# A change to a kernel

A Trainium2 kernel in raw Bass. Each change is traced through the code before it is run; then its result is given, and at the end why.

## The inputs

From the reference program:

~~~python
kernel_name = 'mk_prb_d1_jaxref_r4_77c99b'
_drawn_inputs = setup_inputs
def setup_inputs(seed: int=0):
    np.random.seed(seed)
    _w = jnp.asarray
    def _L0_attn_setup():
        import jax, jax.numpy as jnp
        import numpy as np
        B, N, D = (2, 512, 256)
        H, WS = (16, 128)
        DH = D // H
        HALF = WS // 2
        key = jax.random.key(seed)
        ks = jax.random.split(key, 5)
        return {'x': jax.random.normal(ks[0], (B, N, D), dtype=jnp.float32), 'Wqkv': jax.random.normal(ks[1], (D, 3 * D), dtype=jnp.float32) * 0.02, 'bqkv': jax.random.normal(ks[2], (3 * D,), dtype=jnp.float32) * 0.02, 'Wout': jax.random.normal(ks[3], (D, D), dtype=jnp.float32) * 0.02, 'bout': jax.random.normal(ks[4], (D,), dtype=jnp.float32) * 0.02}
    _L0_attn_in = _L0_attn_setup()
    def _L0_ffn_setup():
        import jax, jax.numpy as jnp
        import numpy as np
        NEG_INF = -1e+30
        def _moe_forward(x, router_w, router_b, w1, b1, w2, b2, top_k=2):
            B, S, D = x.shape
            E = router_w.shape[1]
            logits = jnp.einsum('bsd,de->bse', x, router_w) + router_b
            top_vals, top_idx = jax.lax.top_k(logits, top_k)
            keep = jax.nn.one_hot(top_idx, E, dtype=logits.dtype).sum(-2) > 0
            sparse_logits = jnp.where(keep, logits, NEG_INF)
            gating = jax.nn.softmax(sparse_logits, axis=-1)
            xf = x.reshape(-1, D)
            gf = gating.reshape(-1, E)
            h = jax.nn.relu(jnp.einsum('td,edh->eth', xf, w1) + b1[:, None, :])
            y = jnp.einsum('eth,ehd->etd', h, w2) + b2[:, None, :]
            out = jnp.einsum('etd,te->td', y, gf)
            return out.reshape(B, S, D)
        key = jax.random.key(seed)
        ks = jax.random.split(key, 5)
        B, S, D, E, H = (2, 512, 256, 8, 1024)
        scale = 0.02
        return {'x': jax.random.normal(ks[0], (B, S, D), dtype=jnp.float32), 'router_w': jax.random.normal(ks[1], (D, E), dtype=jnp.float32) * scale, 'router_b': jnp.zeros((E,), dtype=jnp.float32), 'w1': jax.random.normal(ks[2], (E, D, H), dtype=jnp.float32) * scale, 'b1': jnp.zeros((E, H), dtype=jnp.float32), 'w2': jax.random.normal(ks[3], (E, H, D), dtype=jnp.float32) * scale, 'b2': jnp.zeros((E, D), dtype=jnp.float32)}
    _L0_ffn_in = _L0_ffn_setup()
    _d = {'L0_attn_x': _L0_attn_in['x'], 'L0_attn_Wqkv': _L0_attn_in['Wqkv'], 'L0_attn_bqkv': _L0_attn_in['bqkv'], 'L0_attn_Wout': _L0_attn_in['Wout'], 'L0_attn_bout': _L0_attn_in['bout'], 'L0_ffn_router_w': _L0_ffn_in['router_w'], 'L0_ffn_router_b': _L0_ffn_in['router_b'], 'L0_ffn_w1': _L0_ffn_in['w1'], 'L0_ffn_b1': _L0_ffn_in['b1'], 'L0_ffn_w2': _L0_ffn_in['w2'], 'L0_ffn_b2': _L0_ffn_in['b2']}
    _x0 = _d['L0_attn_x']
    _d['L0_attn_x'] = jax.random.normal(jax.random.fold_in(jax.random.key(seed), 1), (8, 512, 256), dtype=_x0.dtype)
    del _x0
    return _d
def setup_inputs(seed=0):
    import zlib
    import numpy as np
    out = dict(_drawn_inputs(seed))
    spreads = {'L0_ffn_router_b': (0.0, 0.303), 'L0_ffn_b1': (0.0, 0.537), 'L0_ffn_b2': (0.0, 0.1)}
    factors = {'L0_attn_Wqkv': 6.085, 'L0_attn_bqkv': 7.665, 'L0_attn_Wout': 5.009, 'L0_attn_bout': 2.933}
    for name, (base, spread) in spreads.items():
        noise = np.random.default_rng([zlib.crc32(name.encode()), seed]).standard_normal(out[name].shape)
        drawn = base * np.exp(spread * noise) if base else spread * noise
        out[name] = jnp.asarray(drawn.astype(out[name].dtype))
    for name, factor in factors.items():
        out[name] = (out[name] * factor).astype(out[name].dtype)
    return out
~~~

## The kernel

This version passes the check below. Parts that the changes do not touch are left out, as marked.

~~~python
from contextlib import ExitStack
import concourse.bass as bass
from concourse import mybir
from concourse.alu_op_type import AluOpType as ALU
F32 = mybir.dt.float32
F32R = mybir.dt.float32r
I32 = mybir.dt.int32
U32 = mybir.dt.uint32
ACT = mybir.ActivationFunctionType
AX = mybir.AxisListType.X
P = 128
B, N, D = 8, 512, 256
T = B * N
H, DH = 16, 16
HALF = 64
E, F = 8, 1024
DC = D // P
FC = F // P
TB = N // P
NT = T // P
VT = TB + 1
HC = P // DH
ROWS = 2 * P
STEPS = (2 * T + E * (ROWS - 1)) // ROWS
RING = 3
assert STEPS % RING == 0
# ... lines 27 to 32 stand in the diff
    def __init__(self, inputs):
        self.x, self.Wqkv, self.bqkv, self.bqk_cols = (inputs[n] for n in ("x", "Wqkv", "bqkv", "bqk_cols"))
        self.Wout, self.bout = inputs["Wout"], inputs["bout"]
        self.router_w, self.router_b = inputs["router_w"], inputs["router_b"]
        self.w1, self.b1_cols, self.w2, self.b2 = (inputs[n] for n in ("w1", "b1_cols", "w2", "b2"))
START = 1
def start(eng, sems):
    for sem in sems:
        eng.sem_inc(sem, START)
def norm_project(nc, g):
    with ExitStack() as ctx:
        def sb(name, shape, dt=F32):
            return ctx.enter_context(nc.sbuf_tensor(name, shape, dt))
        by = {"sp": [], "pool": [], "v": [], "act": [], "pe": []}
        def sem(name, engine):
            by[engine].append(ctx.enter_context(nc.semaphore(name)))
            return by[engine][-1]
        ps = ctx.enter_context(nc.psum_tensor("ps_project", [P, 8, 512], F32))
        w_raw = sb("w_raw", [P, DC, 3 * D])
        w_hi = sb("w_hi", [P, DC, 3 * D], F32R)
        w_lo = sb("w_lo", [P, DC, 3 * D], F32R)
        rw_raw = sb("rw_raw", [P, DC, E])
# ... lines 55 to 63 stand in the diff
        root = sb("root", [P, TB])
        rough = sb("rough", [P, TB])
        newton = sb("newton", [P, TB])
# ... lines 67 to 71 left out
        s_whi = sem("s_whi", "act")
        s_wlo = sem("s_wlo", "v")
# ... lines 74 to 83 left out
        s_lo = sem("s_lo", "v")
        s_lg = sem("s_lg", "pe")
# ... lines 86 to 104 stand in the diff
                load(0, 0)
                sp.dma_start(w_raw[:], g.Wqkv.rearrange("(c p) n -> p c n", p=P)).then_inc(s_w, 16)
                sp.dma_start(rw_raw[:], g.router_w.rearrange("(c p) e -> p c e", p=P)).then_inc(s_w, 16)
                sp.dma_start(rb[:], g.router_b.partition_broadcast(P)).then_inc(s_w, 16)
                sp.dma_start(b_qk[:], g.bqk_cols).then_inc(s_w, 16)
                sp.dma_start(b_v[:], g.bqkv[2 * D:3 * D].partition_broadcast(P)).then_inc(s_w, 16)
                sp.wait_ge(s_x, 16 + START)
                load(1, 1)
                with sp.Fori(0, B // 2) as pair:
                    for par in range(2):
                        b = 2 * pair + par
                        sp.wait_ge(s_x, 16 * b + 32 + START)
                        sp.sem_inc(g.tick, 1)
                        sp.wait_ge(s_xn, b + 1 + START)
                        sp.sem_inc(g.tick, 1)
                        load((b + 2) % B, par)
                        sp.wait_ge(s_xnout, 16 * b + START)
# ... lines 122 to 128 stand in the diff
                start(pool, by["pool"])
                pool.memset(g.ident[:], 0.0).then_inc(s_ident, 1)
# ... lines 131 to 136 stand in the diff
                for buf in (xt_hi, xt_lo):
                    for par in range(2):
                        for c in range(DC):
                            v.memset(buf[:, par, c, 0:HALF].bitcast(F32), 0.0).then_inc(s_pad, 1)
                            v.memset(buf[:, par, c, N + HALF:N + 2 * HALF].bitcast(F32), 0.0).then_inc(s_pad, 1)
                def statistics(b, ring):
# ... lines 143 to 147 left out
                    v.sem_inc(g.tick, 1)
# ... lines 149 to 172 left out
                def lo_of_tokens(b, ring):
                    for c in range(DC):
                        v.wait_ge(s_hi, 2 * b + c + 1 + START)
                        v.tensor_tensor(xt_lo[:, ring, c, HALF:HALF + N], ps[:, bank_t[c], :],
                                        xt_hi[:, ring, c, HALF:HALF + N].bitcast(F32),
# ... lines 178 to 185 stand in the diff
                statistics(1, 1)
                with v.Fori(0, B // 2) as pair:
# ... lines 188 to 197 stand in the diff
                        lg_ps = ps[:, bank_l, 0:TB * 2 * E].rearrange("p (t e) -> p t e", t=TB)
                        v.tensor_tensor(lg[:], lg_ps[:, :, E:2 * E],
                                        rb[:].unsqueeze(1).to_broadcast([P, TB, E]), ALU.add
# ... lines 201 to 213 left out
                v.wait_ge(s_vout, 3 * B + START)
            @block.scalar
            def _(act):
# ... lines 217 to 220 left out
                def hi_of_tokens(b, ring):
                    for c in range(DC):
                        act.wait_ge(s_tr, 2 * b + c + 1 + START)
                        act.activation(xt_hi[:, ring, c, HALF:HALF + N], ps[:, bank_t[c], :],
# ... lines 225 to 241 stand in the diff
            def _(pe):
                start(pe, by["pe"])
                pe.wait_ge(s_ident, 2 + START)
                def transpose_tokens(b, ring):
                    pe.wait_ge(s_xn, b + 1 + START)
                    for c in range(DC):
                        for t in range(TB):
                            ins = pe.transpose(ps[:, bank_t[c], t * P:(t + 1) * P],
# ... lines 250 to 256 stand in the diff
                        b = 2 * pair + par
# ... lines 258 to 267 stand in the diff
                                    ins = pe.matmul(ps[:, bank_qk[m % 2], :], w[:, c, m * P:(m + 1) * P],
                                                    xx[:, c, HALF:HALF + N], start=(n == 0), stop=(n == 5))
                                    n += 1
                            ins.then_inc(s_qk, 1)
# ... lines 272 to 293 left out
def route(nc, g):
    with ExitStack() as ctx:
        def sb(name, shape, dt=F32):
            return ctx.enter_context(nc.sbuf_tensor(name, shape, dt))
        by = {"sp": [], "pool": [], "v": [], "act": [], "pe": []}
        def sem(name, engine):
            by[engine].append(ctx.enter_context(nc.semaphore(name)))
            return by[engine][-1]
        ps = ctx.enter_context(nc.psum_tensor("ps_route", [P, 4, 512], F32))
        before = sb("before", [P, P])
# ... lines 304 to 345 left out
        with nc.Block() as block:
# ... lines 347 to 478 left out
            def _(pe):
# ... lines 480 to 484 left out
                pe.matmul(ps[:, 1, 0:NT * E], ones[:], sel, start=True, stop=True).then_inc(s_count, 1)
def attend(nc, g):
    with ExitStack() as ctx:
        def sb(name, shape, dt=F32):
            return ctx.enter_context(nc.sbuf_tensor(name, shape, dt))
        by = {"sp": [], "pool": [], "v": [], "act": [], "pe": []}
        def sem(name, engine):
            by[engine].append(ctx.enter_context(nc.semaphore(name)))
            return by[engine][-1]
        W = 2 * P
        ps = ctx.enter_context(nc.psum_tensor("ps_attend", [P, 8, 512], F32))
        wo_hi = sb("wo_hi", [P, DC, D], F32R)
# ... lines 497 to 510 stand in the diff
        inv = sb("inv", [P, TB, HC, DH])
        inv_t = sb("inv_t", [P, N])
# ... lines 513 to 519 stand in the diff
        s_const = sem("s_const", "pool")
        s_wohi = sem("s_wohi", "act")
        s_wolo = sem("s_wolo", "v")
# ... lines 523 to 535 stand in the diff
        s_low = sem("s_low", "v")
        s_exp = sem("s_exp3", "act")
        s_t = sem("s_t", "pe")
# ... lines 539 to 549 left out
        s_done = sem("s_done", "v")
# ... lines 551 to 553 left out
        s_sent = [[ctx.enter_context(nc.semaphore(f"s_sent{r}{j}")) for j in range(2)] for r in range(2)]
# ... lines 555 to 560 stand in the diff
            begin = max(0, HALF - P * i)
            end = min(W, N + HALF - P * i)
# ... lines 563 to 611 stand in the diff
                batch(B - 1, False, True)
                sp.wait_ge(s_rows, 16 + START)
                sp.wait_ge(s_out, 16 * B + START)
                sp.wait_ge(s_wload, 32 * (E - 1) + START)
            @block.gpsimd
# ... lines 617 to 641 stand in the diff
                            pool.wait_ge(s_sent[n % 2][j], 16 * (HC * b + n // 2 - LAG // 2))
                            pool.sem_inc(g.tick, 1)
                    if n == LAG:
                        if not first:
                            for j in range(2):
                                pool.wait_ge(s_sent[1][j], 16 * HC * b)
                                pool.sem_inc(g.tick, 1)
# ... lines 649 to 654 left out
                        pool.sem_inc(g.tick, 1)
                    for j in range(2):
                        at = 2 * ((n - LAG) % heads) + j
                        pool.indirect_dma_start(
# ... lines 659 to 665 stand in the diff
                            pool.wait_ge(s_vlo, 2 * b + n // HC + 1 + START)
                            pool.sem_inc(g.tick, 1)
                        if not (first and n < 2):
                            pool.wait_ge(s_pv, m - 1 + START)
                            pool.sem_inc(g.tick, 1)
                        old = DH * ((j - 2) % HC)
                        pool.memset(v_m[:, ring, :, :, old:old + DH].rearrange("p h t d -> p (h t) d").bitcast(F32), 0.0)
                        pool.tensor_copy(v_m[:, ring, :, :, DH * j:DH * (j + 1)].rearrange("p h t d -> p (h t) d"),
                                         v_s[:, :, :, DH * j:DH * (j + 1)].rearrange("p h t d -> p (h t) d")
# ... lines 675 to 686 stand in the diff
                        if 9 <= n < 9 + TB:
                            ins = pool.tensor_tensor(xb[:, n - 9], xb[:, n - 9], b_o[:], ALU.add)
                        if n == 8 + TB:
                            ins.then_inc(s_biased, 1)
                each_batch(pool, batch)
                for n in range(LAG):
                    send(B, n)
# ... lines 694 to 718 stand in the diff
                    if not fresh:
                        v.wait_ge(s_t, 2 * m - 2 + START)
                        v.sem_inc(g.tick, 1)
                    for i in range(TB):
                        f, l, _ = window(i)
                        bank = bank_s[ring][i // 2]
                        ins = v.tensor_tensor_reduce(
                            out=wt[:, ring, i, f:l], in0=ps[:, bank, W * (i % 2) + f:W * (i % 2) + l],
                            in1=band[:, f:l], scale=1.0, scalar=FAR, op0=ALU.add, op1=ALU.min,
                            accum_out=low[:, ring, i:i + 1])
                        if i % 2:
                            ins.then_inc(s_low, 1)
# ... lines 731 to 736 left out
                def invert(b, c):
# ... lines 738 to 741 left out
                    v.tensor_copy(inv[:], inv_s[:].unsqueeze(3).to_broadcast([P, TB, HC, DH])).then_inc(s_inv, 1)
                def normalise(u):
                    v.wait_ge(s_pv, HC * (u + 1) + START)
                    v.wait_ge(s_invs, u + 1 + START)
                    v.tensor_tensor(inv_t[:], ps[:, bank_o, :], inv_t[:], ALU.mult).then_inc(s_a, 1)
                def lo_of_output(u, c):
                    v.wait_ge(s_ahi, u + 1 + START)
                    v.tensor_tensor(a_lo[:, c], inv_t[:], a_hi[:, c].bitcast(F32), ALU.subtract).then_inc(s_alo, 1)
                def add_projected(b, h, bank=bank_m):
                    v.wait_ge(s_biased, b + 1 + START)
# ... lines 752 to 773 stand in the diff
                            lo_of_output(2 * b + n // HC - 1, (n // HC - 1) % DC)
                        if first and n == 3:
                            v.wait_ge(s_wohi, 1 + START)
                            v.tensor_tensor(wo_lo[:], wo_raw, wo_hi[:].bitcast(F32), ALU.subtract
                                            ).then_inc(s_wolo, 1)
                        if n in (3, 5) and not first:
                            add_projected(b - 1, (n - 3) // 2)
                        if n % HC == HC - 1:
                            invert(b, n // HC)
# ... lines 783 to 785 left out
                add_projected(B - 1, 0)
                add_projected(B - 1, 1, bank_t[0])
# ... lines 788 to 805 stand in the diff
                        act.wait_ge(s_vm, heads * b + k + START)
                        act.sem_inc(g.tick, 1)
                    act.activation(v_s[:, 0], g.v_chunk(src, c), ACT.Copy).then_inc(s_vhi, 1)
                def exponentials(b, k, half):
                    m, c, j, ring = heads * b + k, k // HC % DC, k % HC, k % 2
                    if j == 0 and half == 0 and k:
                        act.wait_ge(s_inv, 2 * b + k // HC - 1 + START)
                    act.wait_ge(s_low, 2 * m + half + 1 + START)
                    for i in (2 * half, 2 * half + 1):
                        f, l, _ = window(i)
                        ins = act.activation(wt[:, ring, i, f:l], wt[:, ring, i, f:l], ACT.Exp,
                                             bias=low[:, ring, i:i + 1], scale=-1.0,
                                             accum_out=total[:, c, i, j:j + 1])
                    if half:
                        ins.then_inc(s_exp, 1)
                def hi_of_weights(b, k, fresh):
# ... lines 822 to 824 left out
                    for h in range(2):
                        act.wait_ge(s_t, 2 * m + h + 1 + START)
                        act.activation(pt[:, k % 2, 0, h], ps[:, bank_t[h], :], ACT.Copy).then_inc(s_phi, 1)
                def inverse_out(u, fresh):
# ... lines 829 to 831 left out
                    act.activation(inv_t[:], ps[:, bank_m, :], ACT.Copy).then_inc(s_invs, 1)
                def hi_of_output(u, c, fresh):
                    act.wait_ge(s_a, u + 1 + START)
# ... lines 835 to 863 stand in the diff
                hi_of_output(2 * B - 1, DC - 1, False)
            @block.tensor
# ... lines 866 to 883 stand in the diff
                    pe.wait_ge(s_exp, m + 1 + START)
                    for i in range(TB):
                        if i % 2 == 0 and not fresh:
                            pe.wait_ge(s_plo, 2 * m + i // 2 - 1 + START)
                        for h in range(2):
                            at = (2 * i + h) % TB
                            ins = pe.transpose(ps[:, bank_t[i // 2], at * P:(at + 1) * P],
                                               wt[:, ring, i, h * P:(h + 1) * P], g.ident[:])
                        if i % 2:
                            ins.then_inc(s_t, 1)
                def weighted_values(b, k):
                    m, j, ring = heads * b + k, k % HC, k % 2
# ... lines 896 to 916 left out
                def project(b, h, bank=bank_m):
                    pe.wait_ge(s_wolo, 1 + START)
                    pe.wait_ge(s_alo, 2 * b + 2 + START)
                    if bank == bank_m:
                        pe.wait_ge(s_done, 2 * b + h + START)
# ... lines 922 to 928 left out
                                k += 1
# ... lines 930 to 943 stand in the diff
                            project(b - 1, (n - 2) // 2)
                each_batch(pe, batch)
# ... lines 946 to 949 left out
def experts(nc, g):
    with ExitStack() as ctx:
        def sb(name, shape, dt=F32):
            return ctx.enter_context(nc.sbuf_tensor(name, shape, dt))
        by = {"sp": [], "pool": [], "v": [], "act": [], "pe": []}
        def sem(name, engine):
            by[engine].append(ctx.enter_context(nc.semaphore(name)))
            return by[engine][-1]
        def dma_sem(name):
            return ctx.enter_context(nc.semaphore(name))
        ps = ctx.enter_context(nc.psum_tensor("ps_experts", [P, 8, 512], F32))
# ... lines 961 to 1004 left out
        with nc.Block() as block:
# ... lines 1006 to 1109 left out
            def _(act):
# ... lines 1111 to 1131 left out
                def gated_bias(s, e):
# ... lines 1133 to 1135 left out
                    for h in range(2):
                        ins = act.activation(gated_b2[:, h], b2[:, ds(e, 1), :], ACT.Copy,
                                             scale=g.rows[:, ds(2 * s + h, 1), 1])
                    ins.then_inc(s_gated, 1)
                first = expert_of(act, 0)
# ... lines 1141 to 1206 left out
def build(nc, g):
    with ExitStack() as ctx:
# ... lines 1209 to 1219 stand in the diff
        g.logits = g.entry_at[:].bitcast(F32)
# ... lines 1221 to 1245 stand in the diff
    arrays = {name.split("_", 2)[2]: np.ascontiguousarray(a) for name, a in inputs.items()}
    arrays["bqk_cols"] = np.ascontiguousarray(arrays["bqkv"][:2 * D].reshape(2 * DC, P).T)
    arrays["b1_cols"] = np.ascontiguousarray(arrays["b1"].reshape(E * FC, P).T)
    return arrays
def kernel(**inputs):
# ... lines 1251 to 1254 left out
    g = Shared({
        name: nc.dram_tensor(f"in_{name}", a.shape, mybir.dt.from_np(a.dtype), kind="ExternalInput").ap()
# ... lines 1257 to 1261 left out
~~~

## The check

Each version is built for the chip and then run in the instruction-level simulator with its race detector on. The run must end, and the outputs must be finite and agree with the reference within bounds. A version can fail by a data race, a semaphore race, a deadlock, NaN or inf, wrong values, a read of memory that it has not written, or a refusal by the build. The simulator fills memory that was never written with NaN and refuses most reads of bytes that still belong to an earlier tile.

## Change 1, to the kernel above

~~~diff
--- before.py
+++ after.py
@@ -27,6 +27,9 @@
 SLOTS = STEPS * ROWS
 HT = SLOTS // P
 EPS = 1e-5
+GP = 2
+QK_SPLIT = 4 * 2 * DC * N
+SCALE = -DH ** -0.5
 FAR = 3.0e38
 ds = bass.ds
 class Shared:
@@ -55,9 +58,10 @@
         rw = sb("rw", [P, DC, 2 * E], F32R)
         rb = sb("rb", [P, E])
         b_qk = sb("b_qk", [P, 2 * DC])
+        b_s = sb("b_qk_scaled", [P, 2 * DC])
         b_v = sb("b_v", [P, D])
-        x = sb("x_in", [P, 2, TB, D])
-        xn = sb("xn", [P, 2, TB, D])
+        x = g.pool[:, QK_SPLIT:QK_SPLIT + 2 * TB * D].rearrange("p (r t d) -> p r t d", r=2, t=TB)
+        xn = g.pool[:, QK_SPLIT + 2 * TB * D:QK_SPLIT + 4 * TB * D].rearrange("p (r t d) -> p r t d", r=2, t=TB)
         stats = sb("stats", [P, TB, 6])
         mv = sb("mv", [P, TB, 2])
         var = sb("var", [P, TB])
@@ -86,19 +90,24 @@
         s_lglo = sem("s_lglo", "v")
         s_lgout = sem("s_lgout", "v")
         s_qk = sem("s_qk", "pe")
-        s_qout = sem("s_qout", "act")
-        s_kout = sem("s_kout", "v")
+        s_qkhi = sem("s_qkhi", "act")
+        s_bq = sem("s_bq", "act")
+        s_qklo = sem("s_qklo", "v")
+        s_qkstore = sem("s_qkstore", "sp")
         s_v = sem("s_v", "pe")
         s_vout = sem("s_vout", "v")
         s_pad = sem("s_pad", "v")
         bank_t, bank_l, bank_qk, bank_v = (0, 1), 2, (3, 4), (5, 6, 7)
         v_banks = [(0, 1), (2, 3), (4,)]
+        qk_hi = g.pool[:, 0:2 * 2 * DC * N].rearrange("p (r m n) -> p r m n", r=2, m=2 * DC)
+        qk_lo = g.pool[:, 2 * 2 * DC * N:4 * 2 * DC * N].rearrange("p (r m n) -> p r m n", r=2, m=2 * DC)
         x_rows = g.x.rearrange("b (t p) d -> b p t d", p=P)
         xn_rows = g.xn_dram.rearrange("(b t p) d -> b p t d", t=TB, p=P)
         with nc.Block() as block:
             @block.sync
             def _(sp):
                 start(sp, by["sp"])
+                sp.sem_inc(s_qkstore, 64)
                 def load(b, par):
                     sp.dma_start(x[:, par], x_rows[ds(b, 1)].rearrange("b p t d -> (b p) t d")
                                  ).then_inc(s_x, 16)
@@ -122,7 +131,15 @@
                         sp.sem_inc(g.tick, 1)
                         sp.dma_start(xn_rows[ds(b, 1)].rearrange("b p t d -> (b p) t d"),
                                      xn[:, par]).then_inc(s_xnout, 16)
+                        for half in range(2):
+                            m = slice(half * DC, (half + 1) * DC)
+                            sp.wait_ge(s_qklo, 4 * b + DC * half + DC + START)
+                            sp.sem_inc(g.tick, 1)
+                            for split, of in ((g.hi_dram, qk_hi), (g.lo_dram, qk_lo)):
+                                sp.dma_start(split[ds(b, 1), m].rearrange("b m p n -> (b p) m n"),
+                                             of[:, par, m]).then_inc(s_qkstore, 16)
                 sp.wait_ge(s_xnout, 16 * B + START)
+                sp.wait_ge(s_qkstore, 64 * B + 64 + START)
                 sp.wait_ge(s_x, 16 * (B + 2) + START)
             @block.gpsimd
             def _(pool):
@@ -131,6 +148,8 @@
                 pool.wait_ge(s_ident, 1 + START)
                 pool.affine_select(out=g.ident[:], in_=g.ident[:], compare_op=ALU.not_equal, fill=1.0,
                                    base=0, pattern=[[-1, P]], channel_multiplier=1).then_inc(s_ident, 1)
+                pool.memset(g.q_st[:].rearrange("p r a h n -> p (r a h n)").bitcast(F32), 0.0)
+                pool.memset(g.k_st[:].rearrange("p r a n -> p (r a n)").bitcast(F32), 0.0)
             @block.vector
             def _(v):
                 start(v, by["v"])
@@ -178,8 +197,13 @@
                                         ALU.subtract).then_inc(s_lo, 1)
                 statistics(0, 0)
                 norm(0, 0, True)
-                v.wait_ge(s_whi, 2 + START)
-                v.tensor_tensor(w_lo[:], w_raw[:], w_hi[:].bitcast(F32), ALU.subtract).then_inc(s_wlo, 1)
+                v.wait_ge(s_whi, 3 + START)
+                v.wait_ge(s_bq, 2 + START)
+                v.scalar_tensor_tensor(out=w_lo[:, :, 0:D], in0=w_raw[:, :, 0:D], scalar=SCALE,
+                                       in1=w_hi[:, :, 0:D].bitcast(F32), op0=ALU.mult, op1=ALU.subtract
+                                       ).then_inc(s_wlo, 1)
+                v.tensor_tensor(w_lo[:, :, D:3 * D], w_raw[:, :, D:3 * D], w_hi[:, :, D:3 * D].bitcast(F32),
+                                ALU.subtract).then_inc(s_wlo, 1)
                 v.tensor_tensor(rw[:, :, E:2 * E], rw_raw[:], rw[:, :, 0:E].bitcast(F32),
                                 ALU.subtract).then_inc(s_wlo, 1)
                 lo_of_tokens(0, 0)
@@ -188,10 +212,11 @@
                     for par in range(2):
                         b = 2 * pair + par
                         norm(b + 1, 1 - par)
-                        for m in (2, 3):
-                            v.wait_ge(s_qk, 4 * b + m + 1 + START)
-                            v.tensor_scalar(g.k_of(b, m - 2), ps[:, bank_qk[m % 2], :], b_qk[:, m:m + 1],
-                                            None, ALU.add).then_inc(s_kout, 1)
+                        for m in range(2 * DC):
+                            v.wait_ge(s_qkhi, 4 * b + m + 1 + START)
+                            v.scalar_tensor_tensor(out=qk_lo[:, par, m].bitcast(F32R), in0=ps[:, bank_qk[m % 2], :],
+                                                   scalar=b_s[:, m:m + 1], in1=qk_hi[:, par, m],
+                                                   op0=ALU.add, op1=ALU.subtract).then_inc(s_qklo, 1)
                         statistics(b + 2, par)
                         lo_of_tokens(b + 1, 1 - par)
                         v.wait_ge(s_lg, b + 1 + START)
@@ -225,17 +250,24 @@
                                        ACT.Copy).then_inc(s_hi, 1)
                 variance_root(0)
                 act.wait_ge(s_w, 80 + START)
-                act.activation(w_hi[:], w_raw[:], ACT.Copy).then_inc(s_whi, 1)
+                act.activation(w_hi[:, :, 0:D], w_raw[:, :, 0:D], ACT.Copy, scale=SCALE).then_inc(s_whi, 1)
+                act.activation(w_hi[:, :, D:3 * D], w_raw[:, :, D:3 * D], ACT.Copy).then_inc(s_whi, 1)
+                act.activation(b_s[:, 0:DC], b_qk[:, 0:DC], ACT.Copy, scale=SCALE).then_inc(s_bq, 1)
+                act.activation(b_s[:, DC:2 * DC], b_qk[:, DC:2 * DC], ACT.Copy).then_inc(s_bq, 1)
                 act.activation(rw[:, :, 0:E], rw_raw[:], ACT.Copy).then_inc(s_whi, 1)
                 hi_of_tokens(0, 0)
                 variance_root(1)
+                act.wait_ge(s_bq, 2 + START)
                 with act.Fori(0, B // 2) as pair:
                     for par in range(2):
                         b = 2 * pair + par
-                        for m in (0, 1):
+                        for m in range(2 * DC):
                             act.wait_ge(s_qk, 4 * b + m + 1 + START)
-                            act.activation(g.q_of(b, m), ps[:, bank_qk[m % 2], :], ACT.Identity,
-                                           bias=b_qk[:, m:m + 1]).then_inc(s_qout, 1)
+                            if m == 0:
+                                act.wait_ge(s_qkstore, 64 * b + START)
+                                act.sem_inc(g.tick, 1)
+                            act.activation(qk_hi[:, par, m].bitcast(F32R), ps[:, bank_qk[m % 2], :], ACT.Identity,
+                                           bias=b_s[:, m:m + 1]).then_inc(s_qkhi, 1)
                         hi_of_tokens(b + 1, 1 - par)
                         variance_root(b + 2)
             @block.tensor
@@ -250,7 +282,7 @@
                                                xn[:, ring, t, c * P:(c + 1) * P], g.ident[:])
                         ins.then_inc(s_tr, 1)
                 transpose_tokens(0, 0)
-                pe.wait_ge(s_wlo, 2 + START)
+                pe.wait_ge(s_wlo, 3 + START)
                 pe.wait_ge(s_pad, 16 + START)
                 with pe.Fori(0, B // 2) as pair:
                     for par in range(2):
@@ -258,10 +290,7 @@
                         hi, lo = xt_hi[:, par], xt_lo[:, par]
                         pe.wait_ge(s_lo, 2 * b + 2 + START)
                         for m in range(4):
-                            if m < 2:
-                                pe.wait_ge(s_kout, 2 * b + START)
-                            else:
-                                pe.wait_ge(s_qout, 2 * b + m - 1 + START)
+                            pe.wait_ge(s_qklo, 4 * b + max(m - 1, 0) + START)
                             n = 0
                             for c in range(DC):
                                 for w, xx in ((w_hi, hi), (w_hi, lo), (w_lo, hi)):
@@ -497,14 +526,14 @@
         wo_lo = sb("wo_lo", [P, DC, D], F32R)
         b_o = sb("b_o", [P, D])
         band = sb("band", [P, W])
-        head_rows = sb("head_rows", [P, HC])
-        q_s = sb("q_s", [P, 2, N], F32R)
-        k_s = sb("k_s", [P, 2, 2, N], F32R)
+        q_st, k_st = g.q_st, g.k_st
         v_s = sb("v_s", [P, 2, VT, P], F32R)
-        q_m = sb("q_m", [P, 2, 2, N], F32R)
         v_m = sb("v_m", [P, 2, 2, VT, P], F32R)
-        wo_raw = g.w2_of(0)[:, 0:DC, :]
-        wt = g.pool[:, 0:2 * TB * W].rearrange("p (r t w) -> p r t w", r=2, t=TB)
+        spare = g.spare
+        wt = g.pool[:, spare:spare + 2 * TB * W].rearrange("p (r t w) -> p r t w", r=2, t=TB)
+        wo_raw = g.pool[:, spare + 2 * TB * W:spare + 2 * TB * W + DC * D].rearrange("p (c d) -> p c d", c=DC)
+        xb = g.pool[:, spare + 2 * TB * W + DC * D:spare + 2 * TB * W + DC * D + TB * D].rearrange(
+            "p (t d) -> p t d", t=TB)
         low = sb("low", [P, 2, TB])
         total = sb("total", [P, DC, TB, HC])
         inv_s = sb("inv_s", [P, TB, HC])
@@ -513,7 +542,6 @@
         pt = sb("pt", [P, 2, 2, 2, N], F32R)
         a_hi = sb("a_hi", [P, DC, N], F32R)
         a_lo = sb("a_lo", [P, DC, N], F32R)
-        xb = sb("xb", [P, TB, D])
         entry = sb("entry_b", [P, TB * E, 2])
         entry_at = sb("entry_at_b", [P, TB * E], U32)
         s_in = sem("s_in", "sp")
@@ -523,13 +551,9 @@
         s_xb = sem("s_xb", "sp")
         s_out = sem("s_out", "sp")
         s_wload = sem("s_wload", "sp")
-        s_qhi = sem("s_qhi", "act")
-        s_qlo = sem("s_qlo", "v")
-        s_khi = sem("s_khi", "act")
-        s_klo = sem("s_klo", "pool")
+        s_stack = sem("s_stack", "sp")
         s_vhi = sem("s_vhi", "act")
         s_vlo = sem("s_vlo", "v")
-        s_qm = sem("s_qm", "v")
         s_vz = sem("s_vz", "pool")
         s_vm = sem("s_vm", "pool")
         s_s = sem("s_s", "pe")
@@ -555,6 +579,7 @@
         bank_s, bank_t, bank_o, bank_m = ((0, 1), (2, 3)), (4, 5), 6, 7
         heads = DC * HC
         LAG = 2
+        STACK = 12 * 16
         x_rows = g.x.rearrange("b (t p) d -> b p t d", p=P)
         out_rows = g.out.rearrange("b (t p) d -> b p t d", p=P)
         def window(i):
@@ -563,49 +588,69 @@
             return begin, end, begin + P * i - HALF
         def chunk_of(b, k):
             c = k // HC
-            return (b, c) if c < DC else ((b + 1) % B | b // (B - 1) * (B - 1), c - DC)
+            return (b, c) if c < DC else (b + 1, c - DC)
+        hi_rows = g.hi_dram.rearrange("b (w c) (a h r) n -> b w c h r a n", w=2, h=2, r=DH)
+        lo_rows = g.lo_dram.rearrange("b (w c) (a h r) n -> b w c h r a n", w=2, h=2, r=DH)
+        GROUPS = heads // (2 * GP)
         def each_batch(eng, batch):
-            batch(0, True)
-            with eng.Fori(1, B) as b:
-                batch(b, False)
+            batch(0, True, False)
+            with eng.Fori(1, B - 1) as b:
+                batch(b, False, False)
+            batch(B - 1, False, True)
         with nc.Block() as block:
             @block.sync
             def _(sp):
                 start(sp, by["sp"])
                 sp.dma_start(wo_raw, g.Wout.rearrange("(c p) n -> p c n", p=P)).then_inc(s_in, 16)
                 sp.dma_start(b_o[:], g.bout.partition_broadcast(P)).then_inc(s_in, 16)
-                def load_w1(e):
-                    sp.dma_start(g.w1_of(e), g.w1[ds(e, 1)].rearrange("e (c p) f -> (e p) c f", p=P)
-                                 ).then_inc(s_wload, 16)
+                def load_stack(b, n):
+                    src, c = (b, n * 2 * GP // HC) if n < GROUPS else (b + 1, 0)
+                    a, ring = n * GP % (HC // 2), n % 2
+                    for h in range(2):
+                        for at, q, k in ((0, hi_rows, hi_rows), (1, hi_rows, lo_rows), (2, lo_rows, hi_rows)):
+                            rows = slice(h * HALF + at * DH, h * HALF + (at + 1) * DH)
+                            sp.dma_start(q_st[rows, ring, :, h].bitcast(F32),
+                                         q[ds(src, 1), 0, c, h, :, a:a + GP].rearrange("b r a n -> (b r) a n")
+                                         ).then_inc(s_stack, 16)
+                            sp.dma_start(k_st[rows, ring].bitcast(F32),
+                                         k[ds(src, 1), 1, c, h, :, a:a + GP].rearrange("b r a n -> (b r) a n")
+                                         ).then_inc(s_stack, 16)
+                def next_stack(b, n):
+                    sp.wait_ge(s_s, heads * b + 2 * GP * (n - 1) + START)
+                    sp.sem_inc(g.tick, 1)
+                    load_stack(b, n)
+                load_stack(0, 0)
+                load_stack(0, 1)
                 def batch(b, first, last=False):
+                    next_stack(b, 2)
                     if not first:
+                        sp.wait_ge(s_done, 2 * b + START)
+                        sp.sem_inc(g.tick, 1)
+                        sp.dma_start(out_rows[ds(b - 1, 1)].rearrange("b p t d -> (b p) t d"), xb
+                                     ).then_inc(s_out, 16)
                         sp.wait_ge(s_out, 16 * b + START)
                         sp.sem_inc(g.tick, 1)
-                    sp.dma_start(xb[:], x_rows[ds(b, 1)].rearrange("b p t d -> (b p) t d")).then_inc(s_xb, 16)
-                    sp.wait_ge(s_vlo, 2 * b + 2 + START)
-                    sp.sem_inc(g.tick, 1)
-                    for split in (s_qlo, s_klo, s_vhi):
-                        sp.wait_ge(split, 2 * b + 3 + START)
+                    sp.dma_start(xb, x_rows[ds(b, 1)].rearrange("b p t d -> (b p) t d")).then_inc(s_xb, 16)
+                    next_stack(b, 3)
+                    if not first:
+                        sp.wait_ge(s_wload, 32 * b - 32 + START)
                         sp.sem_inc(g.tick, 1)
-                    if not first:
-                        sp.wait_ge(s_wload, 32 * b - 16 + START)
-                        sp.sem_inc(g.tick, 1)
-                    if not (first or last):
-                        load_w1(b)
-                    if not last:
-                        sp.dma_start(g.w2_of(b), g.w2[ds(b, 1)].rearrange("e (m p) d -> (e p) m d", p=P)
+                        if last:
+                            sp.wait_ge(s_vlo, 2 * b + 2 + START)
+                        sp.dma_start(g.w1_of(b - 1), g.w1[ds(b - 1, 1)].rearrange("e (c p) f -> (e p) c f", p=P)
+                                     ).then_inc(s_wload, 16)
+                        sp.dma_start(g.w2_of(b - 1), g.w2[ds(b - 1, 1)].rearrange("e (m p) d -> (e p) m d", p=P)
                                      ).then_inc(s_wload, 16)
                     if last:
-                        sp.wait_ge(s_t, 2 * heads * B + START)
-                        sp.wait_ge(s_low, 2 * (heads * B + 2) + START)
-                        load_w1(0)
                         for j in range(4):
                             sp.wait_ge(s_sent[j // 2][j % 2], 16 * B * HC)
                         sp.dma_start(g.rows[:], g.table_dram.rearrange("(p h) w -> p h w", p=P)
                                      ).then_inc(s_rows, 16)
-                    sp.wait_ge(s_done, 2 * b + 2 + START)
-                    sp.sem_inc(g.tick, 1)
-                    sp.dma_start(out_rows[ds(b, 1)].rearrange("b p t d -> (b p) t d"), xb[:]).then_inc(s_out, 16)
+                        sp.wait_ge(s_done, 2 * b + 2 + START)
+                        sp.dma_start(out_rows[ds(b, 1)].rearrange("b p t d -> (b p) t d"), xb).then_inc(s_out, 16)
+                    else:
+                        next_stack(b, 4)
+                        next_stack(b, 5)
                 batch(0, True)
                 with sp.Fori(1, B - 1) as b:
                     batch(b, False)
@@ -617,25 +662,17 @@
             def _(pool):
                 start(pool, by["pool"])
                 pool.memset(band[:], 0.0).then_inc(s_vz, 1)
-                pool.memset(head_rows[:], 1.0).then_inc(s_vz, 1)
-                pool.wait_ge(s_vz, 2 + START)
+                pool.wait_ge(s_vz, 1 + START)
                 pool.affine_select(out=band[:], in_=band[:], compare_op=ALU.is_ge, fill=FAR, base=0,
                                    pattern=[[1, W]], channel_multiplier=-1).then_inc(s_vz, 1)
-                pool.affine_select(out=head_rows[:], in_=head_rows[:], compare_op=ALU.is_ge, fill=0.0,
-                                   base=0, pattern=[[-DH, HC]], channel_multiplier=1).then_inc(s_vz, 1)
-                pool.wait_ge(s_vz, 4 + START)
+                pool.wait_ge(s_vz, 2 + START)
                 pool.affine_select(out=band[:], in_=band[:], compare_op=ALU.is_ge, fill=FAR, base=2 * HALF,
                                    pattern=[[-1, W]], channel_multiplier=1).then_inc(s_const, 1)
-                pool.affine_select(out=head_rows[:], in_=head_rows[:], compare_op=ALU.is_ge, fill=0.0,
-                                   base=DH - 1, pattern=[[DH, HC]], channel_multiplier=-1).then_inc(s_const, 1)
-                pool.wait_ge(s_khi, 1 + START)
-                pool.tensor_tensor(k_s[:, 0, 1], g.k_of(0, 0), k_s[:, 0, 0].bitcast(F32), ALU.subtract
-                                   ).then_inc(s_klo, 1)
                 for ring in range(2):
                     pool.memset(v_m[:, ring].bitcast(F32), 0.0).then_inc(s_const, 1)
                 pool.memset(wt[:, :, 0, 0:HALF], 0.0).then_inc(s_const, 1)
                 pool.memset(wt[:, :, TB - 1, W - HALF:W], 0.0).then_inc(s_const, 1)
-                pool.wait_ge(s_const, 6 + START)
+                pool.wait_ge(s_const, 5 + START)
                 def send(b, n, first=False):
                     if not (first and n < LAG + 2):
                         for j in range(2):
@@ -659,7 +696,7 @@
                             g.table_dram, bass.IndirectOffsetOnAxis(ap=entry_at[:, at:at + 1], axis=0),
                             entry[:, at, :], None, bounds_check=SLOTS - 1, oob_is_err=False
                             ).then_inc(s_sent[n % 2][j], 16)
-                def batch(b, first):
+                def batch(b, first, last):
                     for n in range(heads):
                         m, j, ring = heads * b + n, n % HC, n % 2
                         if j == 0:
@@ -675,12 +712,6 @@
                                          ).then_inc(s_vm, 1)
                         if not (first and n < LAG):
                             send(b, n, first)
-                        if n % HC == HC - 4:
-                            src, c = chunk_of(b, n + 4)
-                            pool.wait_ge(s_khi, 2 * b + n // HC + 2 + START)
-                            pool.sem_inc(g.tick, 1)
-                            pool.tensor_tensor(k_s[:, c, 1], g.k_of(src, c), k_s[:, c, 0].bitcast(F32),
-                                               ALU.subtract).then_inc(s_klo, 1)
                         if n == 9:
                             pool.wait_ge(s_xb, 16 * b + 16 + START)
                             pool.sem_inc(g.tick, 1)
@@ -694,25 +725,11 @@
             @block.vector
             def _(v):
                 start(v, by["v"])
-                def lo_of_q(b, k):
-                    u, (src, c) = 2 * b + k // HC, chunk_of(b, k)
-                    v.wait_ge(s_qhi, u + 1 + START)
-                    v.scalar_tensor_tensor(out=q_s[:, 1], in0=g.q_of(src, c), scalar=-DH ** -0.5,
-                                           in1=q_s[:, 0].bitcast(F32), op0=ALU.mult, op1=ALU.subtract
-                                           ).then_inc(s_qlo, 1)
                 def lo_of_values(b, k):
                     u, (src, c) = 2 * b + k // HC, chunk_of(b, k)
                     v.wait_ge(s_vhi, u + 1 + START)
                     v.tensor_tensor(v_s[:, 1], g.v_chunk(src, c), v_s[:, 0].bitcast(F32), ALU.subtract
                                     ).then_inc(s_vlo, 1)
-                def one_head(b, k, fresh=False):
-                    m, j, ring = heads * b + k, k % HC, k % 2
-                    if not fresh:
-                        v.wait_ge(s_s, m - 1 + START)
-                    if j == 0:
-                        v.wait_ge(s_qlo, 2 * b + k // HC + 1 + START)
-                    v.tensor_scalar(q_m[:, ring], q_s[:].bitcast(F32), head_rows[:, j:j + 1], None,
-                                    ALU.mult).then_inc(s_qm, 1)
                 def mask(b, k, fresh=False):
                     m, ring = heads * b + k, k % 2
                     v.wait_ge(s_s, m + 1 + START)
@@ -752,22 +769,16 @@
                     v.wait_ge(s_proj, 2 * b + h + 1 + START)
                     v.tensor_tensor(xb[:, 2 * h:2 * h + 2], ps[:, bank, :].rearrange("p (t d) -> p t d", d=D),
                                     xb[:, 2 * h:2 * h + 2], ALU.add).then_inc(s_done, 1)
-                lo_of_q(0, 0)
-                v.wait_ge(s_const, 2 + START)
-                one_head(0, 0, True)
-                one_head(0, 1, True)
+                v.wait_ge(s_const, 1 + START)
                 mask(0, 0, True)
-                one_head(0, 2)
                 mask(0, 1, True)
-                def batch(b, first):
+                def batch(b, first, last):
                     for n in range(heads):
                         if n % HC == 0:
                             lo_of_values(b, n)
-                        if n % HC == HC - 3:
-                            lo_of_q(b, n + 3)
-                        one_head(b, n + 3)
                         lo_of_weights(b, n)
-                        mask(b, n + 2)
+                        if not (last and n + 2 >= heads):
+                            mask(b, n + 2)
                         if n % HC == 0 and not (first and n == 0):
                             normalise(2 * b + n // HC - 1)
                         if n % HC == 1 and not (first and n == 1):
@@ -788,18 +799,6 @@
             @block.scalar
             def _(act):
                 start(act, by["act"])
-                def hi_of_q(b, k):
-                    src, c = chunk_of(b, k)
-                    if k:
-                        act.wait_ge(s_qm, heads * b + k + START)
-                        act.sem_inc(g.tick, 1)
-                    act.activation(q_s[:, 0], g.q_of(src, c), ACT.Copy, scale=-DH ** -0.5).then_inc(s_qhi, 1)
-                def hi_of_k(b, k):
-                    src, c = chunk_of(b, k)
-                    if k:
-                        act.wait_ge(s_s, heads * b + k - HC + START)
-                        act.sem_inc(g.tick, 1)
-                    act.activation(k_s[:, c, 0], g.k_of(src, c), ACT.Copy).then_inc(s_khi, 1)
                 def hi_of_values(b, k):
                     src, c = chunk_of(b, k)
                     if k:
@@ -835,29 +834,25 @@
                     if not fresh:
                         act.wait_ge(s_proj, u - c + START)
                     act.activation(a_hi[:, c], inv_t[:], ACT.Copy).then_inc(s_ahi, 1)
-                hi_of_q(0, 0)
-                hi_of_k(0, 0)
                 hi_of_values(0, 0)
                 exponentials(0, 0, 0)
                 exponentials(0, 0, 1)
                 exponentials(0, 1, 0)
-                def batch(b, first):
+                def batch(b, first, last):
                     for n in range(heads):
                         hi_of_weights(b, n, first and n < 2)
-                        exponentials(b, n + 1, 1)
+                        if not (last and n + 1 >= heads):
+                            exponentials(b, n + 1, 1)
                         if n % HC == 0 and not (first and n == 0):
                             inverse_out(2 * b + n // HC - 1, first and n == HC)
                         if n % HC == 1 and not (first and n == 1):
                             hi_of_output(2 * b + n // HC - 1, (n // HC - 1) % DC, first)
-                        if n % HC == HC - 5:
-                            hi_of_k(b, n + 5)
-                        if n % HC == HC - 4:
-                            hi_of_q(b, n + 4)
                         if first and n == 2:
                             act.wait_ge(s_in, 32 + START)
                             act.activation(wo_hi[:], wo_raw, ACT.Copy).then_inc(s_wohi, 1)
-                        exponentials(b, n + 2, 0)
-                        if n % HC == HC - 1:
+                        if not (last and n + 2 >= heads):
+                            exponentials(b, n + 2, 0)
+                        if n % HC == HC - 1 and not (last and n + 1 >= heads):
                             hi_of_values(b, n + 1)
                 each_batch(act, batch)
                 inverse_out(2 * B - 1, False)
@@ -866,18 +861,17 @@
             def _(pe):
                 start(pe, by["pe"])
                 def scores(b, k, fresh=False):
-                    m, c, ring = heads * b + k, k // HC % DC, k % 2
-                    pe.wait_ge(s_qm, m + 1 + START)
+                    m, ring = heads * b + k, k % 2
+                    group, a, h = k // (2 * GP), k // 2 % GP, k % 2
+                    if k % (2 * GP) == 0:
+                        pe.wait_ge(s_stack, STACK * (heads // (2 * GP) * b + group + 1) + START)
                     if not fresh:
                         pe.wait_ge(s_low, 2 * m - 2 + START)
-                    if k % HC == 0:
-                        pe.wait_ge(s_klo, 2 * b + k // HC + 1 + START)
                     for i in range(TB):
                         f, l, key = window(i)
-                        for p, (a, kk) in enumerate(((0, 0), (0, 1), (1, 0))):
-                            ins = pe.matmul(ps[:, bank_s[ring][i // 2], W * (i % 2) + f:W * (i % 2) + l],
-                                            q_m[:, ring, a, i * P:(i + 1) * P],
-                                            k_s[:, c, kk, key:key + l - f], start=(p == 0), stop=(p == 2))
+                        ins = pe.matmul(ps[:, bank_s[ring][i // 2], W * (i % 2) + f:W * (i % 2) + l],
+                                        q_st[:, group % 2, a, h, i * P:(i + 1) * P],
+                                        k_st[:, group % 2, a, key:key + l - f], start=True, stop=True)
                     ins.then_inc(s_s, 1)
                 def transposes(b, k, fresh):
                     m, ring = heads * b + k, k % 2
@@ -930,14 +924,15 @@
                     ins.then_inc(s_proj, 1)
                 scores(0, 0, True)
                 scores(0, 1, True)
-                pe.wait_ge(s_const, 6 + START)
-                def batch(b, first):
+                pe.wait_ge(s_const, 5 + START)
+                def batch(b, first, last):
                     for n in range(heads):
                         after_first = not (first and n == 0)
                         transposes(b, n, not after_first)
                         if n % HC == 0 and after_first:
                             transpose_inverse(2 * b + n // HC - 1)
-                        scores(b, n + 2)
+                        if not (last and n + 2 >= heads):
+                            scores(b, n + 2)
                         if after_first:
                             weighted_values(b, n - 1)
                         if n in (2, 4) and not first:
@@ -1209,11 +1204,14 @@
         def sb(name, shape, dt=F32):
             return ctx.enter_context(nc.sbuf_tensor(name, shape, dt))
         g.xn_dram = nc.dram_tensor("xn_rows", (T, D), F32).ap()
+        g.hi_dram = nc.dram_tensor("qk_hi", (B, 2 * DC, P, N), F32).ap()
+        g.lo_dram = nc.dram_tensor("qk_lo", (B, 2 * DC, P, N), F32).ap()
         g.table_dram = nc.dram_tensor("table", (SLOTS, 2), F32).ap()
         per_expert = DC * F + FC * D
-        per_batch = 2 * DC * N + VT * D
+        per_batch = VT * D
         g.pool = sb("weights_qkv", [P, E * per_expert])
-        start = E * per_expert - B * per_batch
+        g.spare = (E - 1) * per_expert
+        start = g.spare - B * per_batch
         g.ident = sb("ident", [P, P])
         g.entry = sb("entry", [P, NT, E, 2])
         g.entry_at = sb("entry_at", [P, NT, E], U32)
@@ -1221,25 +1219,24 @@
         g.rows = sb("rows", [P, HT, 2])
         g.step_expert = sb("step_expert", [P, STEPS], I32)
         per_chunk = per_batch // DC
-        def q_of(b, c):
-            return g.pool[:, ds(b * per_batch + start + c * per_chunk, N)]
-        def k_of(b, c):
-            return g.pool[:, ds(b * per_batch + start + c * per_chunk + N, N)]
         def v_chunk(b, c):
-            return g.pool[:, ds(b * per_batch + start + c * per_chunk + 2 * N, VT * P)].rearrange(
+            return g.pool[:, ds(b * per_batch + start + c * per_chunk, VT * P)].rearrange(
                 "p (t d) -> p t d", d=P)
         def v_of(b, c, t, n):
-            return g.pool[:, ds(b * per_batch + start + c * per_chunk + 2 * N + t * P, n * P)].rearrange(
+            return g.pool[:, ds(b * per_batch + start + c * per_chunk + t * P, n * P)].rearrange(
                 "p (t d) -> p t d", d=P)
         def w1_of(e):
             return g.pool[:, ds(e * per_expert, DC * F)].rearrange("p (c f) -> p c f", c=DC)
         def w2_of(e):
             return g.pool[:, ds(e * per_expert + DC * F, FC * D)].rearrange("p (m d) -> p m d", m=FC)
-        g.q_of, g.k_of, g.v_of, g.v_chunk, g.w1_of, g.w2_of = q_of, k_of, v_of, v_chunk, w1_of, w2_of
+        g.v_of, g.v_chunk, g.w1_of, g.w2_of = v_of, v_chunk, w1_of, w2_of
         g.tick = ctx.enter_context(nc.semaphore("tick"))
-        norm_project(nc, g)
-        route(nc, g)
-        attend(nc, g)
+        with ExitStack() as front:
+            g.q_st = front.enter_context(nc.sbuf_tensor("q_st", [P, 2, GP, 2, N], F32R))
+            g.k_st = front.enter_context(nc.sbuf_tensor("k_st", [P, 2, GP, N], F32R))
+            norm_project(nc, g)
+            route(nc, g)
+            attend(nc, g)
         experts(nc, g)
 def lay_out(inputs):
     import numpy as np
~~~

### Trace

1. Hunks, in order.
 - Constants GP, QK_SPLIT and SCALE.
 - `x` and `xn` move into `g.pool`; `b_s` is new.
 - Semaphores `s_qkhi`, `s_bq`, `s_qklo` and `s_qkstore`; buffers `qk_hi` and `qk_lo` in the pool; sp pre-increments `s_qkstore` by 64.
 - sp stores the splits to `hi_dram` and `lo_dram`.
 - Pool zeroes `q_st` and `k_st`.
 - Vector and Scalar apply SCALE and split q and k; PE waits on `s_qklo`.
 - attend drops `q_s`, `k_s`, `q_m` and `head_rows`; `wt`, `wo_raw` and `xb` move to `spare`.
 - sp gets `load_stack`/`next_stack` on `s_stack`, and the weight loads shift by one batch.
 - The last batch is peeled; `scores` issues one matmul per window.
 - build: DRAM scratch, a new pool layout, and `q_st`/`k_st` around three phases.

2. Pool layout, in floats. per_expert = 2·1024 + 8·256 = 4096, so the pool holds 32768. `qk_hi` is 0..4096, `qk_lo` 4096..8192, `x` 8192..10240 and `xn` 10240..12288. per_batch = 1280, spare = 28672 and start = 18432, so v fills 18432..28672. In spare, `wt` ends at 30720, `wo_raw` at 31232 and `xb` at 32256, all below 32768. These regions are disjoint.

3. Space in attend. Common: 131072 + 512 + 2048 + 1024 + 624 + 156 + 24576 = 160012. Phase: wo 4096, b_o and band 2048, v_s 5120, v_m 10240, low/total/inv_s 416, inv and inv_t 4096, pt 16384, a 8192, entries 384, which is 50976. The sum is 210988 of about 212,800 bytes. The removed buffers held 4096 + 8192 + 8192 + 4096 + 32 = 24608 against 24576 added, so this phase does not grow. norm_project grows by about 8 KiB: roughly 156 KiB common, 18 KiB w and 20 KiB xt, plus small buffers. That fits.

4. Do weight loads overwrite live v? Batch b loads expert b-1. At b=5 that is 16384..20480, touching v of batches 0 and 1. `s_done >= 2b` covers batch b-1. At b=7 it is 24576..28672, touching v of batches 4 to 7, and `s_vlo >= 2*b+2` orders it after the final lo_of_values, which itself follows `s_vhi`. Seven experts make 224 counts, matching `32 * (E - 1)`. Closed.

5. Operands and arithmetic. q carries SCALE in w_hi, w_lo and b_s. Slots 0, 1 and 2 hold q (hi, hi, lo) against k (hi, lo, hi), the three former products. Within a chunk, head = 2a+h; `a, h = k // 2 % GP, k % 2` and `a = n*GP % 4` agree for n = 0..5. Rows of the other h are zero from the Pool memset, which lies an entire block earlier; it carries no semaphore of its own, so its order rests on the block end. F32R is written through bitcasts and DMA. Nothing illegal appears.

6. Deadlock in norm_project? PE at m=2 needs `s_qklo >= 4b+1`, given by m=0; at m=0 it needs 4b, the previous batch. sp issues load(b+2) before blocking on `s_qklo`, so statistics(b+2) can run. In attend, stack 3 is issued after `s_done >= 2b`, which needs v at n=5. PE requires stack 3 only at k=12, issued at n=10. No cycle.

7. Can the intermediate waits on `s_qkstore` be met by other stores? Values: START 1 plus 64, then 64 per batch. Scalar at b=2 waits `64 * b + START` = 129, meant as "batch 0's four stores landed", before overwriting qk_hi ring 0. sp in batch 1 waits for `s_qklo >= 4*b + DC*half + DC + START` and then issues batch 1's stores. No line makes sp wait for batch 0's stores. Batch 1's first half needs only s_qklo 7, while Scalar can still be ahead of its batch 2. So both batches' DMAs may be in flight. The SP waits on `s_x` and `s_xnout` before batch 1's stores cover other transfers.

8. Is there a queue order that saves it? The Trainium skill's page on DMA says completion is not FIFO per issuing engine, and that two DMAs in flight sharing a semaphore can satisfy a wait before the earlier one has landed. Neighbouring code in this kernel respects that: `sp.wait_ge(s_x, 16 + START)` stands before `load(1, 1)` although the buffers differ, and `s_xnout >= 16*b` stands before the next store on it. The new stores have no such wait. The suspicion stays open.

9. Same question for `s_stack`, 12 DMAs or 192 counts per stack. `load_stack(0, 0)` and `load_stack(0, 1)` are issued back to back. PE's first wait is 192·1+1 = 193. Up to 384 counts from 24 DMAs are then in flight, so 193 can come from a mixture while a row group of stack 0 is missing. Middle trip: `next_stack(b, 2)` waits only `s_s >= 16b+4`, the end of group 0, while group 1's stack has not been waited for. Thus stacks 1 and 2 overlap too, and 16b+16 gives the same for stacks 4 and 5. `s_s` proves the old slot is free, not that the previous load landed. This wait is ambiguous from its first use.

10. Waits on totals are safe by contrast: `s_w >= 80`, `s_in >= 32`, the final `64 * B + 64 + START`, and `s_wload >= 32b-32`, issued only after every earlier load is counted. `s_sent` keeps one transfer in flight per semaphore.

11. Last-batch peeling: the guards `n + 2 >= heads` and `n + 1 >= heads` match across Scalar, Vector and PE, and no stack 4 is requested at b=7. `chunk_of` is called with b+1 only for b<7. `xb` is reloaded after `s_out >= 16b`. Counts agree.

12. Weighing. Space, layout, arithmetic and progress close. One intermediate wait can be met by increments of several unordered DMAs: `s_stack` from its first use; the suspicion on `s_qkstore`, from batch 2 of the first phase, stays open. Wrong data or a data race would be a consequence, while the ambiguous wait exists on every schedule, and if it is the one on `s_qkstore`, it comes first in norm_project. The forecast is a semaphore race. What remains uncertain is whether the detector credits transfers of one issuing queue with an order.

Verdict before the run: it fails with a semaphore race (chance of passing: 19 in 100).

### Result

The version failed with a semaphore race.

~~~text
SemaphoreRace: PE (I-3866) waits for semaphore $141 s_stack >= 193, which can be met by SP (I-1104) (incremented it to 1), SP (I-1108) (incremented it to 17), SP (I-1109) (incremented it to 33), SP (I-1110) (incremented it to 49), SP (I-1111) (incremented it to 65), SP (I-1112) (incremented it to 81), SP (I-1113) (incremented it to 97), SP (I-1114) (incremented it to 113), SP (I-1115) (incremented it to 129), SP (I-1116) (incremented it to 145), SP (I-1117) (incremented it to 161), SP (I-1118) (incremented it to 177), SP (I-1119) (incremented it to 193) and also by SP (I-1104) (incremented it to 1), SP (I-1113) (incremented it to 97), SP (I-1114) (incremented it to 113), SP (I-1115) (incremented it to 129), SP (I-1116) (incremented it to 145), SP (I-1117) (incremented it to 161), SP (I-1118) (incremented it to 177), SP (I-1119) (incremented it to 193), SP (I-1120) (incremented it to 209)
~~~

## Trying a fix

Step 9 found this fault: `s_stack >= 193` may count I-1120, the thirteenth transfer, while some of I-1108 to I-1112 are missing. Each ring slot needs its own semaphore. Step 7 suspects `s_qkstore` of the same slip; if so, SP must let one batch's stores land before issuing the next batch's.

~~~diff
--- before.py
+++ after.py
@@ -132,4 +132,6 @@
                         sp.dma_start(xn_rows[ds(b, 1)].rearrange("b p t d -> (b p) t d"),
                                      xn[:, par]).then_inc(s_xnout, 16)
+                        sp.wait_ge(s_qkstore, 64 * b + 64 + START)
+                        sp.sem_inc(g.tick, 1)
                         for half in range(2):
                             m = slice(half * DC, (half + 1) * DC)
@@ -552,5 +554,5 @@
         s_out = sem("s_out", "sp")
         s_wload = sem("s_wload", "sp")
-        s_stack = sem("s_stack", "sp")
+        s_stack = [sem("s_stack0", "sp"), sem("s_stack1", "sp")]
         s_vhi = sem("s_vhi", "act")
         s_vlo = sem("s_vlo", "v")
@@ -612,8 +614,8 @@
                             sp.dma_start(q_st[rows, ring, :, h].bitcast(F32),
                                          q[ds(src, 1), 0, c, h, :, a:a + GP].rearrange("b r a n -> (b r) a n")
-                                         ).then_inc(s_stack, 16)
+                                         ).then_inc(s_stack[ring], 16)
                             sp.dma_start(k_st[rows, ring].bitcast(F32),
                                          k[ds(src, 1), 1, c, h, :, a:a + GP].rearrange("b r a n -> (b r) a n")
-                                         ).then_inc(s_stack, 16)
+                                         ).then_inc(s_stack[ring], 16)
                 def next_stack(b, n):
                     sp.wait_ge(s_s, heads * b + 2 * GP * (n - 1) + START)
@@ -865,5 +867,5 @@
                     group, a, h = k // (2 * GP), k // 2 % GP, k % 2
                     if k % (2 * GP) == 0:
-                        pe.wait_ge(s_stack, STACK * (heads // (2 * GP) * b + group + 1) + START)
+                        pe.wait_ge(s_stack[group % 2], STACK * (GROUPS // 2 * b + group // 2 + 1) + START)
                     if not fresh:
                         pe.wait_ge(s_low, 2 * m - 2 + START)
~~~

Each slot's next twelve loads follow `s_s`, which follows PE's wait for that slot's previous 192 counts, so only the intended transfers can meet a wait. Each batch sends two stacks per slot, hence `GROUPS // 2`. Batch b's stores now follow every count that Scalar's wait in batch b + 1, for `64 * b + 64 + START`, includes. The new SP wait needs only stores already issued. The main risk is a hidden fault, such as the Pool memsets without a semaphore. Chance of passing: 66 in 100.

The patched version passed the check.

The run confirms the patched version as a whole; it was not run on a chip. The patch cures the fault. "Each ring slot needs its own semaphore" and "SP must let one batch's stores land" go too far: a wait before the next stack, or one store semaphore per `par`, would also do. The SP wait chosen gives up overlap between two batches' stores. The last batch sends one stack per slot, not two; `GROUPS // 2` is right because each batch uses two stacks per slot. The race detector reported nothing on the unsignalled Pool memsets, which come a whole block before `attend` uses the buffers.

## Why change 1 failed

The deciding rule is the message's: different sets of increments must not meet one wait. An increment that the wait does not count is safe when it is ordered after the wait, or after the increments that the wait counts; I-1120 was ordered after neither. The skill's DMA page gives the chip's reason, since transfers in flight finish independently. Before the change, q and k stayed in SBUF and such increments came from compute engines in program order. A chip could be harmed too: that page reports stale reads when two DMAs in flight shared a semaphore. Not run on a chip here.

The trace in hindsight. The forecast was right; step 9 decided it, with its 192 counts per stack and 24 DMAs recounting correctly.

Step 12's ranking of `s_qkstore` first, "it comes first in norm_project", did not foretell the report, which names `s_stack`, in the later attend.

Step 9's "`s_s >= 16b+4`" is 16b+5 with START; its claim of overlap stands.

Step 7's counts hold: 1 + 64 + 64 = 129, and no printed sp wait of the failing version separates the stores of batches 0 and 1. The failing run did not report that wait. The patched version adds an order between these stores, which the check had not asked for in the failing run.

Step 3's xt sizes lean on left-out lines.

To carry over. When a change prefetches several multi-DMA loads into ring slots, check whether a second load can be issued on the same semaphore before a wait has counted the first in full, while some wait counts only the first. A wait for the total of all loads issued is not at risk.
